# A change to a kernel

A Trainium2 kernel in Tile for eight cores. Each change is traced through the code before it is run; then its result is given, and at the end why.

## The inputs

From the reference program:

~~~python
kernel_name = 'mk_macaron_d1_jaxref_r8_867f2d'
_drawn_inputs = setup_float32
def setup_float32(seed: int=0):
    np.random.seed(seed)
    _w = jnp.asarray
    def _L0_attn_setup():
        import jax, jax.numpy as jnp
        import numpy as np
        B, L, D = (2, 256, 128)
        H, HD = (16, 64)
        LD = 32
        key = jax.random.key(0)
        ks = jax.random.split(key, 6)
        s = lambda fan_in: 1.0 / np.sqrt(fan_in)
        x_bld = jax.random.normal(ks[0], (B, L, D), dtype=jnp.float32)
        Wq = jax.random.normal(ks[1], (D, H, HD), dtype=jnp.float32) * s(D)
        Wkv_down = jax.random.normal(ks[2], (D, LD), dtype=jnp.float32) * s(D)
        Wk_up = jax.random.normal(ks[3], (LD, H, HD), dtype=jnp.float32) * s(LD)
        Wv_up = jax.random.normal(ks[4], (LD, H, HD), dtype=jnp.float32) * s(LD)
        Wout = jax.random.normal(ks[5], (H, HD, D), dtype=jnp.float32) * s(H * HD)
        return {'x_bld': x_bld, 'Wq': Wq, 'Wkv_down': Wkv_down, 'Wk_up': Wk_up, 'Wv_up': Wv_up, 'Wout': Wout}
    _L0_attn_in = _L0_attn_setup()
    def _L0_ffn_setup():
        import jax, jax.numpy as jnp
        import numpy as np
        INT4_QMAX = 7.0
        def simulate_quantize_int4(w):
            scale = jnp.max(jnp.abs(w)) / INT4_QMAX
            q = jnp.clip(jnp.round(w / scale), -8.0, 7.0)
            return q * scale
        key = jax.random.key(0)
        k_x, k_w, k_bias, k_a, k_b = jax.random.split(key, 5)
        d_in, features, rank = (128, 128, 16)
        x = jax.random.normal(k_x, (4, 1024, d_in), dtype=jnp.float32)
        kernel = jax.random.normal(k_w, (d_in, features), dtype=jnp.float32)
        bias = jax.random.normal(k_bias, (features,), dtype=jnp.float32)
        a = jax.random.normal(k_a, (d_in, rank), dtype=jnp.float32) * (1.0 / np.sqrt(d_in))
        b = jax.random.normal(k_b, (rank, features), dtype=jnp.float32) * 0.01
        return {'x': x, 'kernel': kernel, 'bias': bias, 'a': a, 'b': b}
    _L0_ffn_in = _L0_ffn_setup()
    _d = {'L0_attn_x_bld': _L0_attn_in['x_bld'], 'L0_attn_Wq': _L0_attn_in['Wq'], 'L0_attn_Wkv_down': _L0_attn_in['Wkv_down'], 'L0_attn_Wk_up': _L0_attn_in['Wk_up'], 'L0_attn_Wv_up': _L0_attn_in['Wv_up'], 'L0_attn_Wout': _L0_attn_in['Wout'], 'L0_ffn_kernel': _L0_ffn_in['kernel'], 'L0_ffn_bias': _L0_ffn_in['bias'], 'L0_ffn_a': _L0_ffn_in['a'], 'L0_ffn_b': _L0_ffn_in['b']}
    _x0 = _d['L0_attn_x_bld']
    _d['L0_attn_x_bld'] = jax.random.normal(jax.random.fold_in(jax.random.key(0), 1), (16, 512, 128), dtype=_x0.dtype)
    del _x0
    return _d
def setup_float32(seed=0):
    import zlib
    import numpy as np
    out = dict(_drawn_inputs(seed))
    spreads = {}
    factors = {'L0_ffn_a': 8.0, 'L0_ffn_b': 8.0}
    for name, (base, spread) in spreads.items():
        noise = np.random.default_rng([zlib.crc32(name.encode()), seed]).standard_normal(out[name].shape)
        drawn = base * np.exp(spread * noise) if base else spread * noise
        out[name] = jnp.asarray(drawn.astype(out[name].dtype))
    for name, factor in factors.items():
        out[name] = (out[name] * factor).astype(out[name].dtype)
    return out
def setup_inputs():
    return {k: jnp.asarray(v).astype(jnp.bfloat16) for k, v in setup_float32(0).items()}
~~~

## The kernel

This version passes the check below.

~~~python
import concourse.bass as bass
from concourse import mybir
BF = mybir.dt.bfloat16
F32 = mybir.dt.float32
ALU = mybir.AluOpType
ACTF = mybir.ActivationFunctionType
AX = mybir.AxisListType
NB, L, D = 2, 512, 128
NT = 8
H, HD, LD = 16, 64, 32
MAGIC = 12582912.0
R7 = 0.14285714924335479736328125
def input_shard_spec():
    return {"L0_attn_x_bld": (("core_a", "core_b", "hbm"), None, None)}
def kernel(tc, ins, outs):
    nc = tc.nc
    out = outs[0]
    x = ins["L0_attn_x_bld"]
    Wq, Wkv = ins["L0_attn_Wq"], ins["L0_attn_Wkv_down"]
    Wk, Wv, Wo = ins["L0_attn_Wk_up"], ins["L0_attn_Wv_up"], ins["L0_attn_Wout"]
    kern, bias, la, lb = ins["L0_ffn_kernel"], ins["L0_ffn_bias"], ins["L0_ffn_a"], ins["L0_ffn_b"]
    V, S, G, PE = nc.vector, nc.scalar, nc.gpsimd, nc.tensor
    with tc.sbuf_pool(name="cst", bufs=1) as cst, \
         tc.sbuf_pool(name="wk", bufs=2) as wk, \
         tc.sbuf_pool(name="pp", bufs=3) as pp, \
         tc.psum_pool(name="ps", bufs=2) as ps, \
         tc.psum_pool(name="py", bufs=2) as py, \
         tc.psum_pool(name="pm", bufs=2) as pm:
        x_sb = cst.tile([128, NT, D], BF, name="x_sb")
        xv = x.rearrange("b (t p) d -> p (b t) d", p=128)
        kern_sb = cst.tile([128, 128], BF, name="kern_sb")
        nc.sync.dma_start(out=kern_sb[:], in_=kern[:, :])
        nc.sync.dma_start(out=x_sb[:, 0:4, :], in_=xv[:, 0:4, :])
        wq_sb = cst.tile([128, 8, 128], BF, name="wq_sb")
        S.dma_start(out=wq_sb[:], in_=Wq.rearrange("d (p two) k -> d p (two k)", two=2))
        wk_sb = cst.tile([32, 8, 128], BF, name="wk_sb")
        S.dma_start(out=wk_sb[:], in_=Wk.rearrange("c (p two) k -> c p (two k)", two=2))
        a_sb = cst.tile([128, 16], BF, name="a_sb")
        nc.sync.dma_start(out=a_sb[:], in_=la[:, :])
        b_sb = cst.tile([16, 128], BF, name="b_sb")
        nc.sync.dma_start(out=b_sb[:], in_=lb[:, :])
        wkv_sb = cst.tile([128, 32], BF, name="wkv_sb")
        nc.sync.dma_start(out=wkv_sb[:], in_=Wkv[:, :])
        bias_bc = cst.tile([128, 128], BF, name="bias_bc")
        nc.sync.dma_start(out=bias_bc[:], in_=bias.rearrange("(o f) -> o f", o=1).to_broadcast((128, 128)))
        nc.sync.dma_start(out=x_sb[:, 4:8, :], in_=xv[:, 4:8, :])
        wv_sb = cst.tile([32, 8, 128], BF, name="wv_sb")
        S.dma_start(out=wv_sb[:], in_=Wv.rearrange("c (p two) k -> c p (two k)", two=2))
        wo_sb = cst.tile([128, 8, 128], BF, name="wo_sb")
        S.dma_start(out=wo_sb[:], in_=Wo.rearrange("(p two) k o -> (two k) p o", two=2))
        mhalf = cst.tile([128, 4], F32, name="mhalf")
        G.memset(mhalf[:], -0.5)
        ones = cst.tile([128, 128], BF, name="ones")
        G.memset(ones[:], 1.0)
        ident = cst.tile([128, 128], BF, name="ident")
        G.affine_select(out=ident[:], in_=ones[:], pattern=[[-1, 128]], base=0, channel_multiplier=1,
                        compare_op=ALU.is_equal, fill=0.0)
        wkT = cst.tile([128, 8, 2, 32], BF, name="wkT")
        G.memset(wkT[:], 0.0)
        wvT = cst.tile([128, 8, 128], BF, name="wvT")
        G.memset(wvT[:], 0.0)
        v1 = cst.tile([128, NT, 33], BF, name="v1")
        G.memset(v1[:], 1.0)
        amax = cst.tile([128, 1], BF, name="amax")
        V.tensor_reduce(out=amax[:], in_=kern_sb[:], axis=AX.X, op=ALU.max, apply_absolute_value=True)
        pa = pm.tile([1, 128], BF, name="pa", tag="m")
        PE.transpose(pa[:], amax[:], ident[:])
        gmax = cst.tile([1, 1], BF, name="gmax")
        V.tensor_reduce(out=gmax[:], in_=pa[:], axis=AX.X, op=ALU.max)
        pg = pm.tile([128, 1], F32, name="pg", tag="m")
        PE.matmul(pg[:], ones[0:1, :], gmax[:], start=True, stop=True)
        gm = cst.tile([128, 1], F32, name="gm")
        V.tensor_copy(gm[:], pg[:])
        s0 = cst.tile([128, 1], F32, name="s0")
        V.tensor_scalar(out=s0[:], in0=gm[:], scalar1=R7, scalar2=None, op0=ALU.mult)
        e0 = cst.tile([128, 1], F32, name="e0")
        V.scalar_tensor_tensor(out=e0[:], in0=s0[:], scalar=-8.0, in1=gm[:], op0=ALU.mult, op1=ALU.add)
        V.tensor_tensor(out=e0[:], in0=e0[:], in1=s0[:], op=ALU.add)
        scale = cst.tile([128, 1], F32, name="scale")
        V.scalar_tensor_tensor(out=scale[:], in0=e0[:], scalar=R7, in1=s0[:], op0=ALU.mult, op1=ALU.add)
        rinv = cst.tile([128, 1], F32, name="rinv")
        V.reciprocal(rinv[:], scale[:])
        shi_b = cst.tile([128, 1], BF, name="shi_b")
        V.tensor_copy(shi_b[:], scale[:])
        nhi = cst.tile([128, 1], F32, name="nhi")
        V.tensor_scalar(out=nhi[:], in0=shi_b[:], scalar1=-1.0, scalar2=None, op0=ALU.mult)
        nlo = cst.tile([128, 1], F32, name="nlo")
        V.tensor_tensor(out=nlo[:], in0=shi_b[:], in1=scale[:], op=ALU.subtract)
        q0 = cst.tile([128, 128], F32, name="q0")
        q1 = cst.tile([128, 128], F32, name="q1")
        rs1 = cst.tile([128, 128], F32, name="rs1")
        V.tensor_scalar(out=q0[:], in0=kern_sb[:], scalar1=rinv[:], scalar2=384.0, op0=ALU.mult, op1=ALU.add)
        V.tensor_scalar(out=q0[:], in0=q0[:], scalar1=-384.0, scalar2=None, op0=ALU.add)
        V.scalar_tensor_tensor(out=rs1[:], in0=q0[:], scalar=nhi[:], in1=kern_sb[:], op0=ALU.mult, op1=ALU.add)
        V.scalar_tensor_tensor(out=rs1[:], in0=q0[:], scalar=nlo[:], in1=rs1[:], op0=ALU.mult, op1=ALU.add)
        V.scalar_tensor_tensor(out=q1[:], in0=rs1[:], scalar=rinv[:], in1=q0[:], op0=ALU.mult, op1=ALU.add)
        V.tensor_scalar(out=q1[:], in0=q1[:], scalar1=MAGIC, scalar2=-MAGIC, op0=ALU.add, op1=ALU.add)
        V.tensor_scalar(out=q1[:], in0=q1[:], scalar1=-8.0, scalar2=7.0, op0=ALU.max, op1=ALU.min)
        hs = cst.tile([128, 1], F32, name="hs")
        V.tensor_scalar(out=hs[:], in0=scale[:], scalar1=0.5, scalar2=None, op0=ALU.mult)
        pat = pm.tile([16, 128], BF, name="pat", tag="m")
        PE.transpose(pat[:], a_sb[:], ident[:])
        aT = cst.tile([16, 128], BF, name="aT")
        S.mul(aT[:], pat[:], 0.5)
        pab = pm.tile([128, 128], F32, name="pab", tag="m")
        PE.matmul(pab[:], aT[:], b_sb[:], start=True, stop=True)
        weff = cst.tile([128, 128], BF, name="weff")
        V.scalar_tensor_tensor(out=weff[:], in0=q1[:], scalar=hs[:], in1=pab[:], op0=ALU.mult, op1=ALU.add)
        hb = cst.tile([128, 128], F32, name="hb")
        G.tensor_scalar(out=hb[:], in0=bias_bc[:], scalar1=0.5, scalar2=None, op0=ALU.mult)
        wqT = cst.tile([128, 8, 128], BF, name="wqT")
        for half in range(2):
            pt = pm.tile([128, 4, 128], BF, name="pt", tag="m")
            for i in range(4):
                PE.transpose(pt[:, i, :], wq_sb[:, half * 4 + i, :], ident[:])
            S.copy(wqT[:, half * 4:half * 4 + 4, :], pt[:])
        pk = pm.tile([128, 8, 32], BF, name="pk", tag="m")
        for i in range(8):
            PE.transpose(pk[:, i, :], wk_sb[:, i, :], ident[0:32, 0:32])
        S.copy(wkT[0:64, :, 0, :], pk[0:64, :, :])
        S.copy(wkT[64:128, :, 1, :], pk[64:128, :, :])
        pw = pm.tile([128, 8, 64], F32, name="pw", tag="m")
        for i in range(8):
            PE.matmul(pw[:, i, :], wqT[:, i, :], wkT[:, i, :, :], start=(i == 0), stop=(i == 7), skip_group_check=True)
        wqk = cst.tile([128, 4, 128], BF, name="wqk")
        S.copy(wqk[:], pw[:].rearrange("p (g i) c -> p g (i c)", g=4))
        wkv4 = cst.tile([128, 4, 32], BF, name="wkv4")
        for r in range(4):
            G.tensor_copy(wkv4[:, r, :], wkv_sb[:])
        wvo = cst.tile([128, 4, 128], BF, name="wvo")
        def prep_wvo():
            pv = pm.tile([128, 8, 32], BF, name="pv", tag="m")
            for i in range(8):
                PE.transpose(pv[:, i, :], wv_sb[:, i, :], ident[0:32, 0:32])
            for par in range(2):
                for hh in range(2):
                    V.tensor_copy(
                        wvT[hh * 64:hh * 64 + 64, par::2, par * 64 + hh * 32:par * 64 + hh * 32 + 32],
                        pv[hh * 64:hh * 64 + 64, par::2, :])
            po = pm.tile([128, 4, 128], F32, name="po", tag="m")
            for i in range(8):
                PE.matmul(po[:, i // 2, :], wvT[:, i, :], wo_sb[:, i, :], start=(i == 0), stop=(i == 7),
                          skip_group_check=True)
            V.tensor_copy(wvo[:], po[:])
        x1 = cst.tile([128, NT, D], F32, name="x1")
        xpb = cst.tile([128, NT, D], F32, name="xpb")
        x1nT = cst.tile([128, NT, 128], BF, name="x1nT")
        latT = cst.tile([128, NT, 128], BF, name="latT")
        qT = cst.tile([128, NB, 4, 512], BF, name="qT")
        r_all = cst.tile([128, NT, 16], F32, name="r_all")
        def layernorm(src, n, dst):
            st = wk.tile([128, 4, 6], F32, name="st")
            mv = wk.tile([128, 4, 2], F32, name="mv")
            rs = wk.tile([128, 4], F32, name="rs")
            for i in range(n):
                V.bn_stats(out=st[:, i, :], in_=src[:, i, :])
                V.bn_aggr(out=mv[:, i, :], in_=st[:, i, :])
            ve = wk.tile([128, 4], F32, name="ve")
            G.tensor_scalar(out=ve[:, 0:n], in0=mv[:, 0:n, 1], scalar1=1e-5, scalar2=None, op0=ALU.add)
            G.tensor_tensor(out=rs[:, 0:n], in0=ve[:, 0:n], in1=mhalf[:, 0:n], op=ALU.pow)
            for i in range(n):
                V.tensor_scalar(out=dst[:, i, :], in0=src[:, i, :], scalar1=mv[:, i, 0:1], scalar2=rs[:, i:i + 1],
                                op0=ALU.subtract, op1=ALU.mult)
        def front(b):
            ts = slice(b * 4, b * 4 + 4)
            cp = S.copy if b == 0 else V.tensor_copy
            G.tensor_tensor(out=xpb[:, ts, :], in0=x_sb[:, ts, :], in1=hb[:].unsqueeze(1).to_broadcast((128, 4, 128)), op=ALU.add)
            xn = wk.tile([128, 4, 128], BF, name="xn")
            layernorm(x_sb[:, ts, :], 4, xn)
            pt = pm.tile([128, 4, 128], BF, name="ptx", tag="m")
            for i in range(4):
                PE.transpose(pt[:, i, :], xn[:, i, :], ident[:])
            xnT = wk.tile([128, 4, 128], BF, name="xnT")
            cp(xnT[:], pt[:])
            pf = pm.tile([128, 4, 128], F32, name="pf", tag="m")
            for i in range(4):
                PE.matmul(pf[:, i, :], xnT[:, i, :], weff[:], start=(i == 0), stop=(i == 3), skip_group_check=True)
            V.tensor_tensor(out=x1[:, ts, :], in0=pf[:], in1=xpb[:, ts, :], op=ALU.add)
            xn2 = wk.tile([128, 4, 128], BF, name="xn2")
            layernorm(x1[:, ts, :], 4, xn2)
            pt2 = pm.tile([128, 4, 128], BF, name="pt2", tag="m")
            for i in range(4):
                PE.transpose(pt2[:, i, :], xn2[:, i, :], ident[:])
            cp(x1nT[:, ts, :], pt2[:])
            xT = x1nT[:, ts, :].rearrange("p t c -> p (t c)")
            pl = pm.tile([128, 512], F32, name="pl", tag="m")
            PE.matmul(pl[:], wkv4[:].rearrange("p a c -> p (a c)"), xT, start=True, stop=True)
            cp(latT[:, ts, :], pl[:].rearrange("p (t c) -> p t c", t=4))
            for g in range(4):
                pq = pm.tile([128, 512], F32, name="pq", tag="m")
                PE.matmul(pq[:], wqk[:, g, :], xT, start=True, stop=True)
                cp(qT[:, b, g, :], pq[:])
            pvv = pm.tile([128, 4, 32], F32, name="pvv", tag="m")
            for i in range(4):
                PE.matmul(pvv[:, i, :], x1nT[:, b * 4 + i, :], wkv_sb[:], start=(i == 0), stop=(i == 3), skip_group_check=True)
            V.tensor_copy(v1[:, ts, 0:32], pvv[:])
        def attn(b, qt):
            t = b * 4 + qt
            yn = wk.tile([128, 4, 4, 32], BF, name="yn")
            for jp in range(2):
                y = py.tile([128, 4, 2, 33], F32, name="y")
                for kb in range(qt + 1):
                    s = ps.tile([128, 2, 4, 128], F32, name="s")
                    for jj in range(2):
                        j = jp * 2 + jj
                        PE.matmul(s[:, jj, :, :], latT[32 * j:32 * j + 32, b * 4 + kb, :],
                                  qT[32 * j:32 * j + 32, b, :, qt * 128:qt * 128 + 128], start=True, stop=True)
                    p = pp.tile([128, 2, 4, 128], BF, name="p")
                    S.activation(p[:], s[:], ACTF.Exp, scale=0.125)
                    if kb == qt:
                        G.affine_select(out=p[:], in_=p[:], pattern=[[0, 8], [1, 128]], base=0, channel_multiplier=-1,
                                        compare_op=ALU.is_ge, fill=0.0)
                    for g in range(4):
                        for jj in range(2):
                            first = kb == 0 and g == 0 and jj == 0
                            last = kb == qt and g == 3 and jj == 1
                            PE.matmul(y[:, g, jj, :], p[:, jj, g, :], v1[:, b * 4 + kb, :], start=first, stop=last,
                                      skip_group_check=True)
                rr = r_all[:, t, jp * 8:jp * 8 + 8].rearrange("p (g j) -> p g j", g=4)
                V.reciprocal(rr, y[:, :, :, 32])
                V.tensor_tensor(out=yn[:, :, jp * 2:jp * 2 + 2, :], in0=y[:, :, :, 0:32],
                                in1=rr.unsqueeze(3).to_broadcast((128, 4, 2, 32)), op=ALU.mult)
            return yn
        def tail(b, qt, yn):
            t = b * 4 + qt
            pt = pm.tile([128, 4, 128], BF, name="pty", tag="m")
            for g in range(4):
                PE.transpose(pt[:, g, :], yn[:, g, :, :].rearrange("p a c -> p (a c)"), ident[:])
            ynT = wk.tile([128, 4, 128], BF, name="ynT")
            V.tensor_copy(ynT[:], pt[:])
            po = pm.tile([128, 128], F32, name="pox", tag="m")
            for g in range(4):
                PE.matmul(po[:], ynT[:, g, :], wvo[:, g, :], start=(g == 0), stop=(g == 3))
            x2 = wk.tile([128, 1, 128], F32, name="x2")
            V.tensor_tensor(out=x2[:, 0, :], in0=po[:], in1=x1[:, t, :], op=ALU.add)
            x2b = wk.tile([128, 128], F32, name="x2b")
            G.tensor_tensor(out=x2b[:], in0=x2[:, 0, :], in1=hb[:], op=ALU.add)
            xn3 = wk.tile([128, 1, 128], BF, name="xn3")
            layernorm(x2, 1, xn3)
            pt3 = pm.tile([128, 128], BF, name="pt3", tag="m")
            PE.transpose(pt3[:], xn3[:, 0, :], ident[:])
            xT3 = wk.tile([128, 128], BF, name="xT3")
            V.tensor_copy(xT3[:], pt3[:])
            pf = pm.tile([128, 128], F32, name="pf3", tag="m")
            PE.matmul(pf[:], xT3[:], weff[:], start=True, stop=True)
            V.tensor_tensor(out=osb[:, t, :], in0=pf[:], in1=x2b[:], op=ALU.add)
        osb = cst.tile([128, NT, D], BF, name="osb")
        recv = cst.tile([128, 8, NT, D], BF, name="recv")
        front(0)
        prep_wvo()
        front(1)
        ov = out.rearrange("(r b) (t p) d -> p r (b t) d", r=8, p=128)
        groups = [list(range(8))]
        with tc.collective(replica_groups=groups, shared_outs=[recv[:]], sems=2) as cc:
            for b in range(2):
                for qt in range(4):
                    tail(b, qt, attn(b, qt))
                inc = cc.remote_dma_broadcast_einops(recv[:, :, b * 4:b * 4 + 4, :], osb[:, b * 4:b * 4 + 4, :],
                                                     remote_sem=cc.sems[b], repeat="R p t c -> S p R t c")
                cc.wait_inc(cc.sems[b], inc, acquire=[recv[:, :, b * 4:b * 4 + 4, :]])
                for r in range(8):
                    nc.sync.dma_start(out=ov[:, r, b * 4:b * 4 + 4, :], in_=recv[:, r, b * 4:b * 4 + 4, :])
~~~

## The check

Each version is built for the chip and then run in the instruction-level simulator with its race detector on. The run must end, and the outputs must be finite and agree with the reference within bounds. A version can fail by a data race, a semaphore race, a deadlock, NaN or inf, wrong values, a read of memory that it has not written, or a refusal by the build. The simulator fills memory that was never written with NaN and refuses most reads of bytes that still belong to an earlier tile. Tile gives a tile its slot at its first write; tiles of one tag take their slots in the order in which the code first writes them, while other ready work may be reordered; a deadlock over slots is found when the kernel is built.

## Change 1, to the kernel above

~~~diff
--- before.py
+++ after.py
@@ -5,9 +5,7 @@
 ALU = mybir.AluOpType
 ACTF = mybir.ActivationFunctionType
 AX = mybir.AxisListType
-NB, L, D = 2, 512, 128
 NT = 8
-H, HD, LD = 16, 64, 32
 MAGIC = 12582912.0
 R7 = 0.14285714924335479736328125
 def input_shard_spec():
@@ -22,114 +20,134 @@
     V, S, G, PE = nc.vector, nc.scalar, nc.gpsimd, nc.tensor
     with tc.sbuf_pool(name="cst", bufs=1) as cst, \
          tc.sbuf_pool(name="wk", bufs=2) as wk, \
-         tc.sbuf_pool(name="pp", bufs=3) as pp, \
+         tc.sbuf_pool(name="pp", bufs=6) as pp, \
          tc.psum_pool(name="ps", bufs=2) as ps, \
          tc.psum_pool(name="py", bufs=2) as py, \
          tc.psum_pool(name="pm", bufs=2) as pm:
-        x_sb = cst.tile([128, NT, D], BF, name="x_sb")
+        def m_tile(shape, dt, name):
+            return pm.tile(shape, dt, name=name, tag="m")
+        x_sb = cst.tile([128, NT, 128], BF, name="x_sb")
         xv = x.rearrange("b (t p) d -> p (b t) d", p=128)
         kern_sb = cst.tile([128, 128], BF, name="kern_sb")
+        wq_sb = cst.tile([128, 8, 128], BF, name="wq_sb")
+        wk_sb = cst.tile([32, 8, 128], BF, name="wk_sb")
+        a_sb = cst.tile([128, 16], BF, name="a_sb")
+        b_sb = cst.tile([16, 128], BF, name="b_sb")
+        wkv_sb = cst.tile([128, 32], BF, name="wkv_sb")
+        bias_bc = cst.tile([128, 128], BF, name="bias_bc")
+        wv_sb = cst.tile([32, 8, 128], BF, name="wv_sb")
+        wo_sb = cst.tile([128, 8, 128], BF, name="wo_sb")
         nc.sync.dma_start(out=kern_sb[:], in_=kern[:, :])
-        nc.sync.dma_start(out=x_sb[:, 0:4, :], in_=xv[:, 0:4, :])
-        wq_sb = cst.tile([128, 8, 128], BF, name="wq_sb")
-        S.dma_start(out=wq_sb[:], in_=Wq.rearrange("d (p two) k -> d p (two k)", two=2))
-        wk_sb = cst.tile([32, 8, 128], BF, name="wk_sb")
+        S.dma_start(out=x_sb[:, 0:4, :], in_=xv[:, 0:4, :])
+        nc.sync.dma_start(out=wq_sb[:], in_=Wq.rearrange("d (p two) k -> d p (two k)", two=2))
         S.dma_start(out=wk_sb[:], in_=Wk.rearrange("c (p two) k -> c p (two k)", two=2))
-        a_sb = cst.tile([128, 16], BF, name="a_sb")
         nc.sync.dma_start(out=a_sb[:], in_=la[:, :])
-        b_sb = cst.tile([16, 128], BF, name="b_sb")
         nc.sync.dma_start(out=b_sb[:], in_=lb[:, :])
-        wkv_sb = cst.tile([128, 32], BF, name="wkv_sb")
         nc.sync.dma_start(out=wkv_sb[:], in_=Wkv[:, :])
-        bias_bc = cst.tile([128, 128], BF, name="bias_bc")
         nc.sync.dma_start(out=bias_bc[:], in_=bias.rearrange("(o f) -> o f", o=1).to_broadcast((128, 128)))
         nc.sync.dma_start(out=x_sb[:, 4:8, :], in_=xv[:, 4:8, :])
-        wv_sb = cst.tile([32, 8, 128], BF, name="wv_sb")
-        S.dma_start(out=wv_sb[:], in_=Wv.rearrange("c (p two) k -> c p (two k)", two=2))
-        wo_sb = cst.tile([128, 8, 128], BF, name="wo_sb")
-        S.dma_start(out=wo_sb[:], in_=Wo.rearrange("(p two) k o -> (two k) p o", two=2))
-        mhalf = cst.tile([128, 4], F32, name="mhalf")
-        G.memset(mhalf[:], -0.5)
+        nc.sync.dma_start(out=wv_sb[:], in_=Wv.rearrange("c (p two) k -> c p (two k)", two=2))
+        nc.sync.dma_start(out=wo_sb[:], in_=Wo.rearrange("(p two) k o -> (two k) p o", two=2))
         ones = cst.tile([128, 128], BF, name="ones")
+        ident = cst.tile([128, 128], BF, name="ident")
         G.memset(ones[:], 1.0)
-        ident = cst.tile([128, 128], BF, name="ident")
         G.affine_select(out=ident[:], in_=ones[:], pattern=[[-1, 128]], base=0, channel_multiplier=1,
                         compare_op=ALU.is_equal, fill=0.0)
         wkT = cst.tile([128, 8, 2, 32], BF, name="wkT")
         G.memset(wkT[:], 0.0)
-        wvT = cst.tile([128, 8, 128], BF, name="wvT")
-        G.memset(wvT[:], 0.0)
+        wkvZ = cst.tile([128, 4, 128], BF, name="wkvZ")
+        G.memset(wkvZ[:], 0.0)
+        eps = cst.tile([128, 1], F32, name="eps")
+        G.memset(eps[:], 1e-5)
         v1 = cst.tile([128, NT, 33], BF, name="v1")
         G.memset(v1[:], 1.0)
-        amax = cst.tile([128, 1], BF, name="amax")
-        V.tensor_reduce(out=amax[:], in_=kern_sb[:], axis=AX.X, op=ALU.max, apply_absolute_value=True)
-        pa = pm.tile([1, 128], BF, name="pa", tag="m")
-        PE.transpose(pa[:], amax[:], ident[:])
-        gmax = cst.tile([1, 1], BF, name="gmax")
-        V.tensor_reduce(out=gmax[:], in_=pa[:], axis=AX.X, op=ALU.max)
-        pg = pm.tile([128, 1], F32, name="pg", tag="m")
-        PE.matmul(pg[:], ones[0:1, :], gmax[:], start=True, stop=True)
-        gm = cst.tile([128, 1], F32, name="gm")
-        V.tensor_copy(gm[:], pg[:])
-        s0 = cst.tile([128, 1], F32, name="s0")
-        V.tensor_scalar(out=s0[:], in0=gm[:], scalar1=R7, scalar2=None, op0=ALU.mult)
-        e0 = cst.tile([128, 1], F32, name="e0")
-        V.scalar_tensor_tensor(out=e0[:], in0=s0[:], scalar=-8.0, in1=gm[:], op0=ALU.mult, op1=ALU.add)
-        V.tensor_tensor(out=e0[:], in0=e0[:], in1=s0[:], op=ALU.add)
-        scale = cst.tile([128, 1], F32, name="scale")
-        V.scalar_tensor_tensor(out=scale[:], in0=e0[:], scalar=R7, in1=s0[:], op0=ALU.mult, op1=ALU.add)
-        rinv = cst.tile([128, 1], F32, name="rinv")
-        V.reciprocal(rinv[:], scale[:])
-        shi_b = cst.tile([128, 1], BF, name="shi_b")
-        V.tensor_copy(shi_b[:], scale[:])
-        nhi = cst.tile([128, 1], F32, name="nhi")
-        V.tensor_scalar(out=nhi[:], in0=shi_b[:], scalar1=-1.0, scalar2=None, op0=ALU.mult)
-        nlo = cst.tile([128, 1], F32, name="nlo")
-        V.tensor_tensor(out=nlo[:], in0=shi_b[:], in1=scale[:], op=ALU.subtract)
-        q0 = cst.tile([128, 128], F32, name="q0")
-        q1 = cst.tile([128, 128], F32, name="q1")
-        rs1 = cst.tile([128, 128], F32, name="rs1")
-        V.tensor_scalar(out=q0[:], in0=kern_sb[:], scalar1=rinv[:], scalar2=384.0, op0=ALU.mult, op1=ALU.add)
-        V.tensor_scalar(out=q0[:], in0=q0[:], scalar1=-384.0, scalar2=None, op0=ALU.add)
-        V.scalar_tensor_tensor(out=rs1[:], in0=q0[:], scalar=nhi[:], in1=kern_sb[:], op0=ALU.mult, op1=ALU.add)
-        V.scalar_tensor_tensor(out=rs1[:], in0=q0[:], scalar=nlo[:], in1=rs1[:], op0=ALU.mult, op1=ALU.add)
-        V.scalar_tensor_tensor(out=q1[:], in0=rs1[:], scalar=rinv[:], in1=q0[:], op0=ALU.mult, op1=ALU.add)
-        V.tensor_scalar(out=q1[:], in0=q1[:], scalar1=MAGIC, scalar2=-MAGIC, op0=ALU.add, op1=ALU.add)
-        V.tensor_scalar(out=q1[:], in0=q1[:], scalar1=-8.0, scalar2=7.0, op0=ALU.max, op1=ALU.min)
-        hs = cst.tile([128, 1], F32, name="hs")
-        V.tensor_scalar(out=hs[:], in0=scale[:], scalar1=0.5, scalar2=None, op0=ALU.mult)
-        pat = pm.tile([16, 128], BF, name="pat", tag="m")
-        PE.transpose(pat[:], a_sb[:], ident[:])
-        aT = cst.tile([16, 128], BF, name="aT")
-        S.mul(aT[:], pat[:], 0.5)
-        pab = pm.tile([128, 128], F32, name="pab", tag="m")
-        PE.matmul(pab[:], aT[:], b_sb[:], start=True, stop=True)
+        mhalf = cst.tile([128, 4], F32, name="mhalf")
+        G.memset(mhalf[:], -0.5)
+        cen = cst.tile([128, 128], BF, name="cen")
+        G.tensor_scalar(out=cen[:], in0=ident[:], scalar1=-1.0 / 128, scalar2=None, op0=ALU.add)
+        wvT = cst.tile([128, 8, 128], BF, name="wvT")
+        x1 = cst.tile([128, NT, 128], BF, name="x1")
+        xpb = cst.tile([128, NT, 128], F32, name="xpb")
+        x1nT = cst.tile([128, NT, 128], BF, name="x1nT")
+        latZ = cst.tile([128, NT, 4, 128], BF, name="latZ")
+        qT = cst.tile([128, 2, 4, 512], BF, name="qT")
+        r_all = cst.tile([128, NT, 16], F32, name="r_all")
         weff = cst.tile([128, 128], BF, name="weff")
-        V.scalar_tensor_tensor(out=weff[:], in0=q1[:], scalar=hs[:], in1=pab[:], op0=ALU.mult, op1=ALU.add)
+        wc = cst.tile([128, 128], BF, name="wc")
         hb = cst.tile([128, 128], F32, name="hb")
-        G.tensor_scalar(out=hb[:], in0=bias_bc[:], scalar1=0.5, scalar2=None, op0=ALU.mult)
-        wqT = cst.tile([128, 8, 128], BF, name="wqT")
-        for half in range(2):
-            pt = pm.tile([128, 4, 128], BF, name="pt", tag="m")
-            for i in range(4):
-                PE.transpose(pt[:, i, :], wq_sb[:, half * 4 + i, :], ident[:])
-            S.copy(wqT[:, half * 4:half * 4 + 4, :], pt[:])
-        pk = pm.tile([128, 8, 32], BF, name="pk", tag="m")
-        for i in range(8):
-            PE.transpose(pk[:, i, :], wk_sb[:, i, :], ident[0:32, 0:32])
-        S.copy(wkT[0:64, :, 0, :], pk[0:64, :, :])
-        S.copy(wkT[64:128, :, 1, :], pk[64:128, :, :])
-        pw = pm.tile([128, 8, 64], F32, name="pw", tag="m")
-        for i in range(8):
-            PE.matmul(pw[:, i, :], wqT[:, i, :], wkT[:, i, :, :], start=(i == 0), stop=(i == 7), skip_group_check=True)
         wqk = cst.tile([128, 4, 128], BF, name="wqk")
-        S.copy(wqk[:], pw[:].rearrange("p (g i) c -> p g (i c)", g=4))
-        wkv4 = cst.tile([128, 4, 32], BF, name="wkv4")
-        for r in range(4):
-            G.tensor_copy(wkv4[:, r, :], wkv_sb[:])
         wvo = cst.tile([128, 4, 128], BF, name="wvo")
-        def prep_wvo():
-            pv = pm.tile([128, 8, 32], BF, name="pv", tag="m")
+        osb = cst.tile([128, NT, 128], BF, name="osb")
+        recv = cst.tile([128, 8, NT, 128], BF, name="recv")
+        def weights_quant():
+            small = lambda n: cst.tile([128, 1], F32, name=n)
+            amax = cst.tile([128, 1], BF, name="amax")
+            V.tensor_reduce(out=amax[:], in_=kern_sb[:], axis=AX.X, op=ALU.max, apply_absolute_value=True)
+            pa = m_tile([1, 128], BF, "pa")
+            PE.transpose(pa[:], amax[:], ident[:])
+            yield
+            gmax = cst.tile([1, 1], BF, name="gmax")
+            V.tensor_reduce(out=gmax[:], in_=pa[:], axis=AX.X, op=ALU.max)
+            pg = m_tile([128, 1], F32, "pg")
+            PE.matmul(pg[:], ones[0:1, :], gmax[:], start=True, stop=True)
+            yield
+            rg, gm, s0, e0, e1, scale = small("rg"), small("gm"), small("s0"), small("e0"), small("e1"), small("scale")
+            rinv, d0, d1, nd, hs = small("rinv"), small("d0"), small("d1"), small("nd"), small("hs")
+            q0 = cst.tile([128, 128], F32, name="q0")
+            q1 = cst.tile([128, 128], F32, name="q1")
+            V.tensor_copy(gm[:], pg[:])
+            V.reciprocal(rg[:], pg[:])
+            V.tensor_scalar(out=s0[:], in0=gm[:], scalar1=R7, scalar2=None, op0=ALU.mult)
+            V.tensor_scalar(out=rinv[:], in0=rg[:], scalar1=7.0, scalar2=None, op0=ALU.mult)
+            V.scalar_tensor_tensor(out=e0[:], in0=s0[:], scalar=-8.0, in1=gm[:], op0=ALU.mult, op1=ALU.add)
+            V.tensor_scalar(out=q0[:], in0=kern_sb[:], scalar1=rinv[:], scalar2=384.0, op0=ALU.mult, op1=ALU.add)
+            V.tensor_tensor(out=e1[:], in0=e0[:], in1=s0[:], op=ALU.add)
+            V.tensor_scalar(out=q0[:], in0=q0[:], scalar1=-384.0, scalar2=None, op0=ALU.add)
+            V.scalar_tensor_tensor(out=scale[:], in0=e1[:], scalar=R7, in1=s0[:], op0=ALU.mult, op1=ALU.add)
+            V.scalar_tensor_tensor(out=d0[:], in0=scale[:], scalar=-8.0, in1=gm[:], op0=ALU.mult, op1=ALU.add)
+            V.tensor_scalar(out=hs[:], in0=scale[:], scalar1=0.5, scalar2=None, op0=ALU.mult)
+            V.tensor_tensor(out=d1[:], in0=d0[:], in1=scale[:], op=ALU.add)
+            V.tensor_tensor(out=nd[:], in0=d1[:], in1=rg[:], op=ALU.mult)
+            V.scalar_tensor_tensor(out=q1[:], in0=q0[:], scalar=nd[:], in1=q0[:], op0=ALU.mult, op1=ALU.add)
+            V.tensor_scalar(out=q1[:], in0=q1[:], scalar1=MAGIC, scalar2=-MAGIC, op0=ALU.add, op1=ALU.add)
+            V.tensor_scalar(out=q1[:], in0=q1[:], scalar1=-8.0, scalar2=7.0, op0=ALU.max, op1=ALU.min)
+            yield
+            pat = m_tile([16, 128], BF, "pat")
+            PE.transpose(pat[:], a_sb[:], ident[:])
+            aT = cst.tile([16, 128], BF, name="aT")
+            S.mul(aT[:], pat[:], 0.5)
+            pab = m_tile([128, 128], F32, "pab")
+            PE.matmul(pab[:], aT[:], b_sb[:], start=True, stop=True)
+            V.scalar_tensor_tensor(out=weff[:], in0=q1[:], scalar=hs[:], in1=pab[:], op0=ALU.mult, op1=ALU.add)
+            yield
+            pc = m_tile([128, 128], F32, "pc")
+            PE.matmul(pc[:], cen[:], weff[:], start=True, stop=True)
+            S.copy(wc[:], pc[:])
+            yield
+        def weights_qk():
+            wqT = cst.tile([128, 8, 128], BF, name="wqT")
+            pk = m_tile([128, 8, 32], BF, "pk")
+            for i in range(8):
+                PE.transpose(pk[:, i, :], wk_sb[:, i, :], ident[0:32, 0:32])
+            S.copy(wkT[0:64, :, 0, :], pk[0:64, :, :])
+            S.copy(wkT[64:128, :, 1, :], pk[64:128, :, :])
+            yield
+            for half in range(2):
+                pt = m_tile([128, 4, 128], BF, "pt")
+                for i in range(4):
+                    PE.transpose(pt[:, i, :], wq_sb[:, half * 4 + i, :], ident[:])
+                S.copy(wqT[:, half * 4:half * 4 + 4, :], pt[:])
+                yield
+            for r in range(4):
+                G.tensor_copy(wkvZ[:, r, 32 * r:32 * r + 32], wkv_sb[:])
+            pw = m_tile([128, 8, 64], F32, "pw")
+            for i in range(8):
+                PE.matmul(pw[:, i, :], wqT[:, i, :], wkT[:, i, :, :], start=(i == 0), stop=(i == 7), skip_group_check=True)
+            S.copy(wqk[:], pw[:].rearrange("p (g i) c -> p g (i c)", g=4))
+            yield
+        def weights_vo():
+            G.memset(wvT[:], 0.0)
+            pv = m_tile([128, 8, 32], BF, "pv")
             for i in range(8):
                 PE.transpose(pv[:, i, :], wv_sb[:, i, :], ident[0:32, 0:32])
             for par in range(2):
@@ -137,124 +155,206 @@
                     V.tensor_copy(
                         wvT[hh * 64:hh * 64 + 64, par::2, par * 64 + hh * 32:par * 64 + hh * 32 + 32],
                         pv[hh * 64:hh * 64 + 64, par::2, :])
-            po = pm.tile([128, 4, 128], F32, name="po", tag="m")
+            yield
+            po = m_tile([128, 4, 128], F32, "po")
             for i in range(8):
                 PE.matmul(po[:, i // 2, :], wvT[:, i, :], wo_sb[:, i, :], start=(i == 0), stop=(i == 7),
                           skip_group_check=True)
             V.tensor_copy(wvo[:], po[:])
-        x1 = cst.tile([128, NT, D], F32, name="x1")
-        xpb = cst.tile([128, NT, D], F32, name="xpb")
-        x1nT = cst.tile([128, NT, 128], BF, name="x1nT")
-        latT = cst.tile([128, NT, 128], BF, name="latT")
-        qT = cst.tile([128, NB, 4, 512], BF, name="qT")
-        r_all = cst.tile([128, NT, 16], F32, name="r_all")
-        def layernorm(src, n, dst):
+            yield
+        def stats(src, n, fast):
             st = wk.tile([128, 4, 6], F32, name="st")
             mv = wk.tile([128, 4, 2], F32, name="mv")
             rs = wk.tile([128, 4], F32, name="rs")
             for i in range(n):
                 V.bn_stats(out=st[:, i, :], in_=src[:, i, :])
+            for i in range(n):
                 V.bn_aggr(out=mv[:, i, :], in_=st[:, i, :])
             ve = wk.tile([128, 4], F32, name="ve")
-            G.tensor_scalar(out=ve[:, 0:n], in0=mv[:, 0:n, 1], scalar1=1e-5, scalar2=None, op0=ALU.add)
-            G.tensor_tensor(out=rs[:, 0:n], in0=ve[:, 0:n], in1=mhalf[:, 0:n], op=ALU.pow)
+            if fast:
+                S.activation(ve[:, 0:n], mv[:, 0:n, 1], ACTF.Ln, bias=eps[:])
+                S.activation(rs[:, 0:n], ve[:, 0:n], ACTF.Exp, scale=-0.5)
+            else:
+                G.tensor_scalar(out=ve[:, 0:n], in0=mv[:, 0:n, 1], scalar1=1e-5, scalar2=None, op0=ALU.add)
+                G.tensor_tensor(out=rs[:, 0:n], in0=ve[:, 0:n], in1=mhalf[:, 0:n], op=ALU.pow)
+            return mv, rs
+        def apply(src, mv, rs, n, dst):
             for i in range(n):
                 V.tensor_scalar(out=dst[:, i, :], in0=src[:, i, :], scalar1=mv[:, i, 0:1], scalar2=rs[:, i:i + 1],
                                 op0=ALU.subtract, op1=ALU.mult)
-        def front(b):
-            ts = slice(b * 4, b * 4 + 4)
-            cp = S.copy if b == 0 else V.tensor_copy
-            G.tensor_tensor(out=xpb[:, ts, :], in0=x_sb[:, ts, :], in1=hb[:].unsqueeze(1).to_broadcast((128, 4, 128)), op=ALU.add)
-            xn = wk.tile([128, 4, 128], BF, name="xn")
-            layernorm(x_sb[:, ts, :], 4, xn)
-            pt = pm.tile([128, 4, 128], BF, name="ptx", tag="m")
-            for i in range(4):
-                PE.transpose(pt[:, i, :], xn[:, i, :], ident[:])
+        def front(t0, n, head):
+            b, c0 = t0 // 4, (t0 % 4) * 128
+            ts = slice(t0, t0 + n)
+            N = n * 128
+            cp = S.copy if head else V.tensor_copy
+            pt = m_tile([128, n, 128], BF, "ptx")
             xnT = wk.tile([128, 4, 128], BF, name="xnT")
-            cp(xnT[:], pt[:])
-            pf = pm.tile([128, 4, 128], F32, name="pf", tag="m")
-            for i in range(4):
-                PE.matmul(pf[:, i, :], xnT[:, i, :], weff[:], start=(i == 0), stop=(i == 3), skip_group_check=True)
-            V.tensor_tensor(out=x1[:, ts, :], in0=pf[:], in1=xpb[:, ts, :], op=ALU.add)
+            mv, rs = stats(x_sb[:, ts, :], n, head)
+            yield
+            if head:
+                xn = wk.tile([128, 4, 128], BF, name="xn")
+                apply(x_sb[:, ts, :], mv, rs, n, xn)
+            for i in range(n):
+                PE.transpose(pt[:, i, :], xn[:, i, :] if head else x_sb[:, t0 + i, :], ident[:])
+            cp(xnT[:, 0:n, :], pt[:])
+            yield
+            G.tensor_tensor(out=xpb[:, ts, :], in0=x_sb[:, ts, :], in1=hb[:].unsqueeze(1).to_broadcast((128, n, 128)), op=ALU.add)
+            pf = m_tile([128, n, 128], F32, "pf")
+            for i in range(n):
+                PE.matmul(pf[:, i, :], xnT[:, i, :], weff[:] if head else wc[:], start=(i == 0), stop=(i == n - 1),
+                          skip_group_check=True)
+            if head:
+                V.tensor_tensor(out=x1[:, ts, :], in0=pf[:], in1=xpb[:, ts, :], op=ALU.add)
+            else:
+                for i in range(n):
+                    V.scalar_tensor_tensor(out=x1[:, t0 + i, :], in0=pf[:, i, :], scalar=rs[:, i:i + 1],
+                                           in1=xpb[:, t0 + i, :], op0=ALU.mult, op1=ALU.add)
+            yield
             xn2 = wk.tile([128, 4, 128], BF, name="xn2")
-            layernorm(x1[:, ts, :], 4, xn2)
-            pt2 = pm.tile([128, 4, 128], BF, name="pt2", tag="m")
-            for i in range(4):
+            mv, rs = stats(x1[:, ts, :], n, head)
+            yield
+            apply(x1[:, ts, :], mv, rs, n, xn2)
+            pt2 = m_tile([128, n, 128], BF, "pt2")
+            for i in range(n):
                 PE.transpose(pt2[:, i, :], xn2[:, i, :], ident[:])
             cp(x1nT[:, ts, :], pt2[:])
+            yield
             xT = x1nT[:, ts, :].rearrange("p t c -> p (t c)")
-            pl = pm.tile([128, 512], F32, name="pl", tag="m")
-            PE.matmul(pl[:], wkv4[:].rearrange("p a c -> p (a c)"), xT, start=True, stop=True)
-            cp(latT[:, ts, :], pl[:].rearrange("p (t c) -> p t c", t=4))
+            if n == 1:
+                pl = m_tile([128, 4, 128], F32, "pl")
+                for j in range(4):
+                    PE.matmul(pl[:, j, :], wkvZ[:, j, :], xT, start=(j == 0), stop=(j == 3), skip_group_check=True)
+                cp(latZ[:, t0, :, :], pl[:])
+                pq = m_tile([128, 4, 128], F32, "pq")
+                for g in range(4):
+                    PE.matmul(pq[:, g, :], wqk[:, g, :], xT, start=(g == 0), stop=(g == 3), skip_group_check=True)
+                V.tensor_copy(qT[:, b, :, c0:c0 + N], pq[:])
+            else:
+                for j in range(4):
+                    pl = m_tile([128, n, 128], F32, "pl")
+                    PE.matmul(pl[:], wkvZ[:, j, :], xT, start=True, stop=True)
+                    V.tensor_copy(latZ[:, ts, j, :], pl[:])
+                    yield
+                    pq = m_tile([128, N], F32, "pq")
+                    PE.matmul(pq[:], wqk[:, j, :], xT, start=True, stop=True)
+                    V.tensor_copy(qT[:, b, j, c0:c0 + N], pq[:])
+                    yield
+            pvv = m_tile([128, n, 32], F32, "pvv")
+            for i in range(n):
+                PE.matmul(pvv[:, i, :], x1nT[:, t0 + i, :], wkv_sb[:], start=(i == 0), stop=(i == n - 1), skip_group_check=True)
+            V.tensor_copy(v1[:, ts, 0:32], pvv[:])
+            yield
+        def tail(b, qt, yn, last):
+            t = b * 4 + qt
+            pt = m_tile([128, 4, 128], BF, "pty")
             for g in range(4):
-                pq = pm.tile([128, 512], F32, name="pq", tag="m")
-                PE.matmul(pq[:], wqk[:, g, :], xT, start=True, stop=True)
-                cp(qT[:, b, g, :], pq[:])
-            pvv = pm.tile([128, 4, 32], F32, name="pvv", tag="m")
-            for i in range(4):
-                PE.matmul(pvv[:, i, :], x1nT[:, b * 4 + i, :], wkv_sb[:], start=(i == 0), stop=(i == 3), skip_group_check=True)
-            V.tensor_copy(v1[:, ts, 0:32], pvv[:])
-        def attn(b, qt):
+                PE.transpose(pt[:, g, :], yn[:, g, :, :].rearrange("p a c -> p (a c)"), ident[:])
+            ynT = wk.tile([128, 4, 128], BF, name="ynT")
+            V.tensor_copy(ynT[:], pt[:])
+            yield
+            po = m_tile([128, 128], F32, "pox")
+            for g in range(4):
+                PE.matmul(po[:], ynT[:, g, :], wvo[:, g, :], start=(g == 0), stop=(g == 3))
+            x2 = wk.tile([128, 1, 128], BF, name="x2")
+            V.tensor_tensor(out=x2[:, 0, :], in0=po[:], in1=x1[:, t, :], op=ALU.add)
+            yield
+            x2b = wk.tile([128, 128], F32, name="x2b")
+            pt3 = m_tile([128, 128], BF, "pt3")
+            PE.transpose(pt3[:], x2[:, 0, :], ident[:])
+            xT3 = wk.tile([128, 128], BF, name="xT3")
+            V.tensor_copy(xT3[:], pt3[:])
+            mv, rs = stats(x2, 1, last)
+            G.tensor_tensor(out=x2b[:], in0=x2[:, 0, :], in1=hb[:], op=ALU.add)
+            yield
+            pf = m_tile([128, 128], F32, "pf3")
+            PE.matmul(pf[:], xT3[:], wc[:], start=True, stop=True)
+            V.scalar_tensor_tensor(out=osb[:, t, :], in0=pf[:], scalar=rs[:, 0:1], in1=x2b[:], op0=ALU.mult, op1=ALU.add)
+            yield
+        def drain(*gens):
+            gens = list(gens)
+            while gens:
+                for g in list(gens):
+                    if next(g, 0) == 0:
+                        gens.remove(g)
+        order = [(0, 0), (0, 1), (0, 2), (0, 3), (1, 3), (1, 2), (1, 1), (1, 0)]
+        chunks = []
+        for b, qt in order:
+            for jp in range(2):
+                kbs = [qt] + list(range(qt))
+                for i, kb in enumerate(kbs):
+                    chunks.append((b, qt, jp, kb, i == 0, i == len(kbs) - 1))
+        state = {}
+        bg = []
+        def emit_S(c):
+            b, qt, jp, kb, first, last = c
+            s = ps.tile([128, 2, 4, 128], F32, name="s")
+            for jj in range(2):
+                PE.matmul(s[:, jj, :, :], latZ[:, b * 4 + kb, jp * 2 + jj, :],
+                          qT[:, b, :, qt * 128:qt * 128 + 128], start=True, stop=True)
+            p = pp.tile([128, 2, 4, 128], BF, name="p")
+            S.activation(p[:], s[:], ACTF.Exp, scale=0.125)
+            if kb == qt:
+                G.affine_select(out=p[:], in_=p[:], pattern=[[0, 8], [1, 128]], base=0, channel_multiplier=-1,
+                                compare_op=ALU.is_ge, fill=0.0)
+            return p
+        def emit_AV(c, p):
+            b, qt, jp, kb, first, last = c
             t = b * 4 + qt
-            yn = wk.tile([128, 4, 4, 32], BF, name="yn")
-            for jp in range(2):
-                y = py.tile([128, 4, 2, 33], F32, name="y")
-                for kb in range(qt + 1):
-                    s = ps.tile([128, 2, 4, 128], F32, name="s")
-                    for jj in range(2):
-                        j = jp * 2 + jj
-                        PE.matmul(s[:, jj, :, :], latT[32 * j:32 * j + 32, b * 4 + kb, :],
-                                  qT[32 * j:32 * j + 32, b, :, qt * 128:qt * 128 + 128], start=True, stop=True)
-                    p = pp.tile([128, 2, 4, 128], BF, name="p")
-                    S.activation(p[:], s[:], ACTF.Exp, scale=0.125)
-                    if kb == qt:
-                        G.affine_select(out=p[:], in_=p[:], pattern=[[0, 8], [1, 128]], base=0, channel_multiplier=-1,
-                                        compare_op=ALU.is_ge, fill=0.0)
-                    for g in range(4):
-                        for jj in range(2):
-                            first = kb == 0 and g == 0 and jj == 0
-                            last = kb == qt and g == 3 and jj == 1
-                            PE.matmul(y[:, g, jj, :], p[:, jj, g, :], v1[:, b * 4 + kb, :], start=first, stop=last,
-                                      skip_group_check=True)
+            if first:
+                state["y", t, jp] = py.tile([128, 4, 2, 33], F32, name="y")
+                if jp == 0:
+                    state["yn", t] = wk.tile([128, 4, 4, 32], BF, name="yn")
+            y, yn = state["y", t, jp], state["yn", t]
+            for g in range(4):
+                for jj in range(2):
+                    PE.matmul(y[:, g, jj, :], p[:, jj, g, :], v1[:, b * 4 + kb, :],
+                              start=first and g == 0 and jj == 0, stop=last and g == 3 and jj == 1,
+                              skip_group_check=True)
+            if last:
                 rr = r_all[:, t, jp * 8:jp * 8 + 8].rearrange("p (g j) -> p g j", g=4)
                 V.reciprocal(rr, y[:, :, :, 32])
                 V.tensor_tensor(out=yn[:, :, jp * 2:jp * 2 + 2, :], in0=y[:, :, :, 0:32],
                                 in1=rr.unsqueeze(3).to_broadcast((128, 4, 2, 32)), op=ALU.mult)
-            return yn
-        def tail(b, qt, yn):
-            t = b * 4 + qt
-            pt = pm.tile([128, 4, 128], BF, name="pty", tag="m")
-            for g in range(4):
-                PE.transpose(pt[:, g, :], yn[:, g, :, :].rearrange("p a c -> p (a c)"), ident[:])
-            ynT = wk.tile([128, 4, 128], BF, name="ynT")
-            V.tensor_copy(ynT[:], pt[:])
-            po = pm.tile([128, 128], F32, name="pox", tag="m")
-            for g in range(4):
-                PE.matmul(po[:], ynT[:, g, :], wvo[:, g, :], start=(g == 0), stop=(g == 3))
-            x2 = wk.tile([128, 1, 128], F32, name="x2")
-            V.tensor_tensor(out=x2[:, 0, :], in0=po[:], in1=x1[:, t, :], op=ALU.add)
-            x2b = wk.tile([128, 128], F32, name="x2b")
-            G.tensor_tensor(out=x2b[:], in0=x2[:, 0, :], in1=hb[:], op=ALU.add)
-            xn3 = wk.tile([128, 1, 128], BF, name="xn3")
-            layernorm(x2, 1, xn3)
-            pt3 = pm.tile([128, 128], BF, name="pt3", tag="m")
-            PE.transpose(pt3[:], xn3[:, 0, :], ident[:])
-            xT3 = wk.tile([128, 128], BF, name="xT3")
-            V.tensor_copy(xT3[:], pt3[:])
-            pf = pm.tile([128, 128], F32, name="pf3", tag="m")
-            PE.matmul(pf[:], xT3[:], weff[:], start=True, stop=True)
-            V.tensor_tensor(out=osb[:, t, :], in0=pf[:], in1=x2b[:], op=ALU.add)
-        osb = cst.tile([128, NT, D], BF, name="osb")
-        recv = cst.tile([128, 8, NT, D], BF, name="recv")
-        front(0)
-        prep_wvo()
-        front(1)
+                if jp == 1:
+                    bg.append(("tail", t, tail(b, qt, yn, t == 4)))
+        def bg_step(k=1):
+            for _ in range(k):
+                while bg:
+                    if next(bg[0][2], 0) == 0:
+                        done.append(bg.pop(0)[1])
+                        continue
+                    break
+        done = []
+        def need(t):
+            while any(kind == "front" and t in tt for kind, tt, _ in bg):
+                bg_step()
         ov = out.rearrange("(r b) (t p) d -> p r (b t) d", r=8, p=128)
-        groups = [list(range(8))]
-        with tc.collective(replica_groups=groups, shared_outs=[recv[:]], sems=2) as cc:
+        with tc.collective(replica_groups=[list(range(8))], shared_outs=[recv[:]], sems=2) as cc:
+            G.tensor_scalar(out=hb[:], in0=bias_bc[:], scalar1=0.5, scalar2=None, op0=ALU.mult)
+            wq_g, qk_g, f0 = weights_quant(), weights_qk(), front(0, 1, True)
+            next(wq_g), next(f0), next(wq_g), next(f0), next(wq_g), next(wq_g)
+            next(f0), next(f0), next(qk_g), next(qk_g), next(qk_g)
+            drain(qk_g)
+            drain(f0, wq_g)
+            bg.append(("front", (1,), front(1, 1, False)))
+            bg.append(("front", (2, 3), front(2, 2, False)))
+            bg.append(("w", (), weights_vo()))
+            bg.append(("front", (4, 5, 6, 7), front(4, 4, False)))
+            pend = []
+            LAG = 2
+            for i, c in enumerate(chunks):
+                need(c[0] * 4 + c[1])
+                p = emit_S(c)
+                pend.append((c, p))
+                if len(pend) > LAG:
+                    emit_AV(*pend.pop(0))
+                bg_step(2)
+            while pend:
+                emit_AV(*pend.pop(0))
+                bg_step(2)
+            while bg:
+                bg_step()
             for b in range(2):
-                for qt in range(4):
-                    tail(b, qt, attn(b, qt))
                 inc = cc.remote_dma_broadcast_einops(recv[:, :, b * 4:b * 4 + 4, :], osb[:, b * 4:b * 4 + 4, :],
                                                      remote_sem=cc.sems[b], repeat="R p t c -> S p R t c")
                 cc.wait_inc(cc.sems[b], inc, acquire=[recv[:, :, b * 4:b * 4 + 4, :]])
~~~

### Trace

1. Hunks in order. Constants go. `pp` goes from 3 to 6 buffers; `m_tile` wraps `pm` with tag "m". Load queues are permuted. `wkvZ`, `eps`, `cen`, `wc`, `latZ` are new; `x1` and `x2` become BF. Quantization uses `rg`, `d0`, `d1`, `nd`. Weight work, `front` and `tail` become generators. `layernorm` splits into `stats` (Ln/Exp when fast) and `apply`. Attention becomes 40 chunks with LAG 2 and a background list `bg`. All of it now sits inside `tc.collective`; both broadcasts follow at the end.

2. PSUM. `s` is 2·4·128·4 = 4096 bytes, two banks, two buffers: 4 banks. `y` is 1056 bytes: 2 banks. `pm` has no tile above 2048 bytes: 2 banks. The total is 8, which fits. SBUF growth (`latZ` 8 KiB instead of 2, `p` 12 KiB instead of 6) is small.

3. Is each new name written before its first read in the prologue? `wq_g` steps are pa; pg; quantization; pat/pab/`weff`; `wc`. The first line runs wq1, f0-1, wq2, f0-2, wq3, wq4. Then f0-3 reads `weff[:]` and `xpb`, whose `hb` was written at the top of the block. `qk_g` runs three steps and `drain(qk_g)` the fourth, writing `wkvZ` and `wqk`. `drain(f0, wq_g)` runs f0-5, then wq5 (`wc`), then f0-6, which reads `wkvZ` and `wqk`. Non-head fronts read `wc` later. The generators yield None, so `next(g, 0) == 0` holds only at exhaustion. The order is sound.

4. Are partly used `pm` tiles a deadlock? `pt` is named before `stats` in `front` but first written by the transposes one step later, so it holds no slot between. First writes run pa, pg, ptx, pat, pab, pf, pk, pt, pt, pw, pt2, pc, pl, pq, pvv. Each is consumed within its own step, or in the next step for pa and pg; pa is read by `gmax` before the pg matmul. No consumer needs a later "m" tile.

5. `bg` by hand, i = chunk. i=0,1: front(1) steps 1–4. i=2: `need(1)` finishes steps 5, 6 and starts front(2,3); AV of chunk 0 follows. i=3: AV of chunk 1 appends tail 0 behind `weights_vo` and front(4..7). i=6: `need(2)` finishes the 14 steps of front(2,3) and runs `weights_vo` step 1; its second step and front(4..7) step 1 follow. i=7..13: front(4..7) runs through its 14 steps, and at i=13 its end is followed by tail 0 step 1. At i=20 `need(7)` finds no front left. Since `bg` is FIFO, `wvo` precedes every tail in code order.

6. `yn` has two slots in `wk`. Tiles for t=0 and t=1 are first written by AV of chunks 0 and 3. The tile for t=2 is first written at AV of chunk 8, at i=10, while tail 0 reads `yn` of t=0 only at i=13. Does that close a cycle? The write on VectorE waits for tail 0's PE transposes. Those need a `pm` slot, hence the VectorE copies of front(4..7) from steps 8–14, which stand later in code than the blocked multiply. None of those copies reads `yn`, `y` or anything derived from t=2, and their `wk` tags are not used by the blocked work. Ready work of other tags may be moved ahead, so the scheduler can issue them and tail 0 step 1 first.

7. Does the blocked t=2 hold `y`? `y` of (2, jp 0) stays occupied; (2, jp 1), chunks 9–11, takes the other slot. The next `y`, for (3, 0), is first written at AV of chunk 12, i=14, after tail 0 step 1 in code. `p` is freed by the AV matmuls, and chunks 8–12 never hold six unreadable tiles. No edge returns from tail 0 to t=2. In-order issue on VectorE would be a cycle, but the stated rule permits reordering.

8. Later `yn` reuse. t=3 is first written at i=17 and needs tail 1 step 1, at i=15. t=7 at i=25 needs t=2's tail, begun at i=17. t=6 at i=32 needs t=3's tail, which is appended at i=21; t=5 at i=37 needs t=7's, appended at i=29; t=4 in the `pend` loop needs t=6's, appended at i=35. All precede.

9. `mv` and `rs` across yields: only `bg[0]` runs, so one generator holds them. In a non-head front the first `rs` is read by the `scalar_tensor_tensor` for `x1` before the second `stats`. In a tail it is read before the next tail starts. Two slots suffice.

10. Scores. `wkvZ[:, r, 32 * r:32 * r + 32]` makes `latZ[:, t, j, :]` hold the latent on partitions 32j..32j+31 and zeros elsewhere, so contracting 128 partitions against `qT` selects head j exactly. front(1) writes c0=128 width 128; front(2,3) c0=256 width 256; front(4..7) c0=0 width 512. With n=1 all four j/g land in one bank with start only on the first; the clear covers the bank and the others overwrite, as the Trainium skill's PSUM page says of disjoint columns.

11. AV order starts with kb == qt, masked first; a sum does not care. `start` is on the first chunk's first matmul, `stop` on the last. For qt=0 both flags are true on one chunk.

12. Centering: `cen` = I − 1/128, entries 127/128 and −1/128, exact in bf16 and symmetric. `wc` is the column-centred weight, so raw x·`wc`·rs equals the normalised x times weight; adding `xpb` follows. In a tail `x2` is BF and transposed raw, the same identity. BF `x1`/`x2` adds rounding near the output's own. Ln(var+eps) then Exp(−0.5·) gives the inverse root.

13. Quantization: d1 = gm − 7·scale, nd = d1/gm, so q0·(1+nd) is k/scale to first order. q0 is 7k/gm snapped to 2^-15 by adding 384; exact half ties stay ties and nd then nudges them as the true scale would. With 8-bit significands a non-tie lies at least about 1/510 from a half, far beyond the snap.

14. Operand rules: VectorE instructions take one PSUM tensor (`pf`, `pab`, `po`, or `y`) with SBUF partners; GpSimd touches only SBUF; transposes are BF to BF; `pl[:]` as [128, n, 128] has the element count of `xT`. `small` gives each [128, 1] tile its own name. `eps` is a [128, 1] pointer bias.

15. Collective: all tails are drained by `while bg`, so `osb` is complete before b=0's broadcast; the semaphores, acquires and stores keep their lines.

16. Weighing. No certain fault emerges. The riskiest new access is the first write of `yn` for t=2 while tail 0 waits behind front(4..7); it closes because tail 0's transposes depend only on `yn` of t=0 and freely schedulable front copies. Should the builder not reorder there, a deadlock would come first. The forecast is a pass.

Verdict before the run: it passes the check (chance of passing: 75 in 100).

### Result

The version passed the check.

## Why change 1 passed

A near version read memory that it had not written, or went out of bounds:

~~~text
concourse.bass_interp.WorkerFailure: Worker process crashed during simulation: 1 (exit code 1), 2 (exit code 1), 3 (exit code 1), 4 (exit code 1), 5 (exit code 1), 6 (exit code 1), 7 (exit code 1), 8 (exit code 1)
Worker 1 raised RuntimeError: Attempt to read data for sbuf tensor hb_158 (id: 33) accessed memory that's uninitialized
(The other workers' errors are in this exception's `raised`, and on stderr.)
~~~

From that version to this one:

~~~diff
--- before.py
+++ after.py
@@ -121,5 +121,4 @@
             V.scalar_tensor_tensor(out=weff[:], in0=q1[:], scalar=hs[:], in1=pab[:], op0=ALU.mult, op1=ALU.add)
             yield
-            G.tensor_scalar(out=hb[:], in0=bias_bc[:], scalar1=0.5, scalar2=None, op0=ALU.mult)
             pc = m_tile([128, 128], F32, "pc")
             PE.matmul(pc[:], cen[:], weff[:], start=True, stop=True)
@@ -332,5 +331,10 @@
         ov = out.rearrange("(r b) (t p) d -> p r (b t) d", r=8, p=128)
         with tc.collective(replica_groups=[list(range(8))], shared_outs=[recv[:]], sems=2) as cc:
-            drain(weights_quant(), front(0, 1, True), weights_qk())
+            G.tensor_scalar(out=hb[:], in0=bias_bc[:], scalar1=0.5, scalar2=None, op0=ALU.mult)
+            wq_g, qk_g, f0 = weights_quant(), weights_qk(), front(0, 1, True)
+            next(wq_g), next(f0), next(wq_g), next(f0), next(wq_g), next(wq_g)
+            next(f0), next(f0), next(qk_g), next(qk_g), next(qk_g)
+            drain(qk_g)
+            drain(f0, wq_g)
             bg.append(("front", (1,), front(1, 1, False)))
             bg.append(("front", (2, 3), front(2, 2, False)))
~~~

The prologue is where order could most easily break: the third `next(f0)` emits `in1=hb[:].unsqueeze(1).to_broadcast((128, n, 128))` and, because `head` is true, a matmul on `weff[:]`. Tile takes dependencies from the order of the code, so each writer must be emitted earlier; a later write orders nothing for an earlier read.

Here `G.tensor_scalar(out=hb[:]` opens the collective block, and the fourth `next(wq_g)`, which writes `weff`, precedes the third `next(f0)`. `qk_g` is drained before the sixth step of `f0` reads `wkvZ` and `wqk`.

The near version ran `drain(weights_quant(), front(0, 1, True), weights_qk())`, one step of each per round. `hb` was written in the fifth step of `weights_quant`, round five, while `front` read it in round three. The message names it: `sbuf tensor hb_158 ... accessed memory that's uninitialized`. `weff`, written in round four, was read too early as well; the message does not name it.

The rule comes from the code and the message. In the kernel before the change straight-line code protected the pair: `hb` was written before `front(0)` was called.

On a chip. No chip run of this version is shown, and a pass in the simulator leaves that open.

The trace in hindsight. Step 3 decided it: it walked the `next` calls and placed `hb`, `weff`, `wkvZ` and `wqk` before their readers. Step 13 is false at "at least about 1/510 from a half": bf16 167/16 against a maximum of 146 gives 1169/2336, only 1/2336 from a half. With 8-bit significands no non-tie comes nearer than 1/4080 (1/(16m) with m at most 255), which still exceeds the 2^-15 snap, so its conclusion stands. The chunk, step and slot counts of steps 5 to 8 recount correctly. Steps 6 and 7 rested on the stated rule that ready work may be reordered past the blocked `yn` multiply; the clean build settles that no slot deadlock arises there.

To carry over. When straight-line preparation is split into generators advanced by hand or in rounds, list for each step the tiles it reads and check that the step writing each of them is emitted earlier, counting `next` calls and rounds.
